# A change to a kernel

A Trainium2 kernel in Tile for eight cores. Each change is traced through the code before it is run; then its result is given, and at the end why.

## The inputs

From the reference program:

~~~python
kernel_name = 'mk_cond_seq_d2_seqx_r2_06de17'
~~~

The reference program's inputs, by name, type and shape, before any split over the cores:

~~~text
x: bfloat16 [8, 512, 512]
cond_2048: bfloat16 [8, 1024]
mask_BxSx1_fk1: bfloat16 [8, 512, 1]
L0_cond_ln_w: bfloat16 [512]
L0_cond_ln_b: bfloat16 [512]
L0_cond_Wq: bfloat16 [512, 512]
L0_cond_bq: bfloat16 [512]
L0_cond_Wk: bfloat16 [512, 512]
L0_cond_bk: bfloat16 [512]
L0_cond_Wv: bfloat16 [512, 512]
L0_cond_bv: bfloat16 [512]
L0_cond_W_emb: bfloat16 [1024, 1024]
L0_cond_b_emb: bfloat16 [1024]
L0_cond_ln2_w: bfloat16 [512]
L0_cond_ln2_b: bfloat16 [512]
L0_cond_W_out: bfloat16 [512, 512]
L0_cond_b_out: bfloat16 [512]
L1_cond_ln_g: bfloat16 [512]
L1_cond_ln_b: bfloat16 [512]
L1_cond_ada_w: bfloat16 [1536, 1024]
L1_cond_ada_b: bfloat16 [1536]
L1_cond_in_proj_w: bfloat16 [2048, 512]
L1_cond_conv_w: bfloat16 [1024, 4]
L1_cond_conv_b: bfloat16 [1024]
L1_cond_x_proj_w: bfloat16 [96, 1024]
L1_cond_dt_proj_w: bfloat16 [1024, 64]
L1_cond_dt_proj_b: bfloat16 [1024]
L1_cond_A_log: bfloat16 [1024, 16]
L1_cond_D_param: bfloat16 [1024]
L1_cond_out_proj_w: bfloat16 [512, 1024]
~~~

## The kernel

This version passes the check below.

~~~python
import concourse.bass as bass
import concourse.tile as tile
from concourse import mybir
from concourse.masks import make_identity
BF = mybir.dt.bfloat16
F32 = mybir.dt.float32
AF = mybir.ActivationFunctionType
ALU = mybir.AluOpType
AX = mybir.AxisListType
ET = mybir.EngineType
CORES = ("core_a", "core_b", "hbm")
EPS = 1e-5
N = 16
HALF = 256
NSPLIT = 3
NDA = 6
SET_EXP = "natural_log_exp_and_others"
def input_shard_spec():
    return {
        "x": (CORES, None, None),
        "cond_2048": (CORES, None),
        "mask_BxSx1_fk1": (CORES, None, None),
    }
def kernel(tc: tile.TileContext, ins: dict, outs: list) -> None:
    nc = tc.nc
    engines = {ET.Activation, ET.PE, ET.DVE, ET.Pool, ET.SP}
    with tc.sbuf_pool(name="keep", bufs=1) as keep, tc.tile_pool(name="dr", bufs=1, space=bass.MemoryType.DRAM) as dr:
        with tc.sbuf_pool(name="early", bufs=1) as early, tc.psum_pool(name="ps", bufs=8) as ps:
            with tc.manual_schedule(engines=engines):
                env = front(tc, nc, ins, keep, early, ps, dr)
        with (
            tc.sbuf_pool(name="late", bufs=1, reuse_waits="tile") as late,
            tc.psum_pool(name="ps2", bufs=1, reuse_waits="tile") as ps2,
        ):
            with tc.manual_schedule(engines=engines):
                back(tc, nc, outs[0], keep, late, ps2, dr, env)
class Env:
    pass
def front(tc, nc, ins, keep, early, ps, dr):
    V, S, G, PE, SY = nc.vector, nc.scalar, nc.gpsimd, nc.tensor, nc.sync
    def mm_tile(shape, dt=F32, name="mm"):
        return ps.tile(shape, dt, name=name, tag="mm", bufs=7)
    x_sb = early.tile([128, 4, 512], BF, name="x_sb")
    x_ap = ins["x"].rearrange("b (i p) d -> p (b i) d", p=128)
    for i in range(4):
        (SY if i % 2 == 0 else S).dma_start(out=x_sb[:, i, :], in_=x_ap[:, i, :])
    rows_a = early.tile([16, 128], BF, name="rows_a")
    def vec_rows(eng, dst, nm):
        eng.dma_start(out=dst, in_=ins[nm].rearrange("(r f) -> r f", f=128))
    def row(nm, name, eng, lo=0, hi=512):
        t = early.tile([1, hi - lo], BF, name=name)
        eng.dma_start(out=t[:], in_=ins[nm][lo:hi].rearrange("(o f) -> o f", o=1))
        return t
    def load_w(nm, eng, kt, f):
        t = early.tile([128, kt, f], BF, name="w_" + nm)
        eng.dma_start(out=t[:], in_=ins[nm].rearrange("(k p) f -> p k f", p=128))
        return t
    vec_rows(SY, rows_a[0:4, :], "L0_cond_ln_w")
    vec_rows(S, rows_a[4:8, :], "L0_cond_ln_b")
    S.preload_act_table_set(SET_EXP)
    SY.dma_start(out=rows_a[8:16, :], in_=ins["cond_2048"].rearrange("b (r f) -> (b r) f", f=128))
    wk = load_w("L0_cond_Wk", SY, 4, 512)
    kv_rows = early.tile([2, 512], BF, name="kv_rows")
    kb_rows = early.tile([2, 512], BF, name="kb_rows")
    warm = early.tile([128, 512], BF, name="warm")
    V.memset(warm[:], 0.0)
    V.memset(kv_rows[:], 1.0)
    V.memset(kb_rows[:], 1.0)
    mrow = early.tile([1, 512], BF, name="mrow")
    mcol_bf = early.tile([128, 4], BF, name="mcol_bf")
    G.dma_start(out=mrow[:], in_=ins["mask_BxSx1_fk1"].rearrange("b t o -> (b o) t"))
    G.dma_start(out=kb_rows[1:2, :], in_=ins["L0_cond_bk"].rearrange("(o f) -> o f", o=1))
    G.dma_start(out=mcol_bf[:], in_=ins["mask_BxSx1_fk1"].rearrange("b (i p) o -> p (b i o)", p=128))
    wv = load_w("L0_cond_Wv", SY, 4, 512)
    bvB = early.tile([128, 512], BF, name="bvB")
    SY.dma_start(out=bvB[:], in_=ins["L0_cond_bv"][0:512].partition_broadcast(128))
    wq = load_w("L0_cond_Wq", SY, 4, 512)
    convw = early.tile([128, 8, 4], BF, name="convw")
    SY.dma_start(out=convw[:], in_=ins["L1_cond_conv_w"].rearrange("(e p) j -> p e j", p=128))
    bq_row = row("L0_cond_bq", "bq_row", SY)
    row_specs = [("L0_cond_b_emb", 8), ("L0_cond_ln2_w", 4), ("L0_cond_ln2_b", 4), ("L1_cond_ln_g", 4),
                 ("L1_cond_ln_b", 4), ("L1_cond_ada_b", 12), ("L1_cond_conv_b", 8), ("L1_cond_D_param", 8)]
    nb = sum(r for _, r in row_specs)
    rows_b = early.tile([nb, 128], BF, name="rows_b")
    off_b, o = {}, 0
    for nm, r in row_specs:
        off_b[nm] = (o, o + r)
        o += r
    for nm, _ in row_specs:
        vec_rows(SY, rows_b[off_b[nm][0]:off_b[nm][1], :], nm)
    wemb = load_w("L0_cond_W_emb", SY, 8, 1024)
    bo_row = row("L0_cond_b_out", "bo_row", SY)
    wout0 = load_w("L0_cond_W_out", SY, 4, 512)
    alog = early.tile([128, 8, N], BF, name="alog")
    SY.dma_start(out=alog[:], in_=ins["L1_cond_A_log"].rearrange("(e p) n -> p e n", p=128))
    dtw_n = early.tile([128, 8, 64], BF, name="dtw_n")
    SY.dma_start(out=dtw_n[:], in_=ins["L1_cond_dt_proj_w"].rearrange("(e p) r -> p e r", p=128))
    dtwT = keep.tile([97, 1024], BF, name="dtwT")
    V.memset(dtwT[64:96, :], 0.0)
    SY.dma_start(out=dtwT[96:97, :], in_=ins["L1_cond_dt_proj_b"].rearrange("(o f) -> o f", o=1))
    gate_row = early.tile([1, 512], BF, name="gate_row")
    SY.dma_start(out=gate_row[:], in_=ins["L1_cond_ada_b"][1024:1536].rearrange("(o f) -> o f", o=1))
    adaT = early.tile([128, 8, 1024], BF, name="adaT")
    adaG = early.tile([128, 8, 512], BF, name="adaG")
    SY.dma_start_transpose(out=adaT[:], in_=ins["L1_cond_ada_w"][0:1024, :])
    SY.dma_start_transpose(out=adaG[:], in_=ins["L1_cond_ada_w"][1024:1536, :])
    winT = keep.tile([128, 4, 2048], BF, name="winT")
    SY.dma_start_transpose(out=winT[:, :, 0:1024], in_=ins["L1_cond_in_proj_w"][0:1024, :])
    xpT = keep.tile([128, 8, 96], BF, name="xpT")
    SY.dma_start_transpose(out=xpT[:], in_=ins["L1_cond_x_proj_w"][:, :])
    SY.dma_start_transpose(out=winT[:, :, 1024:2048], in_=ins["L1_cond_in_proj_w"][1024:2048, :])
    ident = keep.tile([128, 128], BF, name="ident")
    make_identity(nc, ident[:])
    nhalf = keep.tile([128, 4], F32, name="nhalf")
    V.memset(nhalf[:], -0.5)
    eps_c = keep.tile([128, 1], F32, name="eps_c")
    V.memset(eps_c[:], EPS)
    ones_row = early.tile([1, 128], BF, name="ones_row")
    V.memset(ones_row[:], 1.0)
    ind2 = early.tile([128, 2], BF, name="ind2")
    V.memset(ind2[:], 0.0)
    V.memset(ind2[0:64, 0:1], 1.0)
    V.memset(ind2[64:128, 1:2], 1.0)
    att_bd = early.tile([128, 4, 128], BF, name="att_bd")
    G.memset(att_bd[:], 0.0)
    mcol = early.tile([128, 4], F32, name="mcol")
    G.tensor_copy(out=mcol[:], in_=mcol_bf[:])
    G.tensor_scalar(out=kv_rows[0:1, :], in0=mrow[:], scalar1=-1.0, scalar2=1.0e6, op0=ALU.add, op1=ALU.mult)
    xin = keep.tile([128, 8, 515], BF, name="xin")
    G.memset(xin[:, :, 0:3], 0.0)
    xd = keep.tile([97, 512], BF, name="xd")
    G.memset(xd[96:97, :], 1.0)
    pw = ps.tile([128, 512], F32, name="pw", tag="pw", bufs=1)
    def fill(n):
        for _ in range(n):
            PE.matmul(pw[:, 0:448], lhsT=warm[:, 0:128], rhs=warm[:, 0:448], start=True, stop=True)
    fill(10)
    def stats(src, name):
        st = early.tile([128, 6], F32, name=name + "_st", tag="st", bufs=4)
        V.bn_stats(out=st[:], in_=src)
        mv = early.tile([128, 2], F32, name=name + "_mv", tag="mv", bufs=8)
        V.bn_aggr(out=mv[:], in_=st[:])
        return mv
    def rstd_act(mv, name):
        r = early.tile([128, 1], F32, name=name + "_r", tag="rstd", bufs=8)
        S.activation(out=r[:], in_=mv[:, 1:2], func=AF.Ln, bias=eps_c[:])
        S.activation(out=r[:], in_=r[:], func=AF.Exp, scale=-0.5)
        return r
    def rstd_pool(mv, name):
        r = early.tile([128, 1], F32, name=name + "_r", tag="rstd", bufs=8)
        V.tensor_scalar_add(out=mv[:, 1:2], in0=mv[:, 1:2], scalar1=EPS)
        G.tensor_tensor(out=r[:], in0=mv[:, 1:2], in1=nhalf[:, 0:1], op=ALU.pow)
        return r
    def hat(dst, src, mv, r):
        V.tensor_scalar(out=dst, in0=src, scalar1=mv[:, 0:1], scalar2=r[:], op0=ALU.subtract, op1=ALU.mult)
    xhat = early.tile([128, 4, 512], BF, name="xhat", tag="t2")
    xnT = early.tile([128, 4, 512], BF, name="xnT")
    pend = []
    for i in range(4):
        mv = stats(x_sb[:, i, :], f"ln1_{i}")
        pend.append((mv, rstd_act(mv, f"ln1_{i}")))
        if i >= 1:
            hat(xhat[:, i - 1, :], x_sb[:, i - 1, :], *pend[i - 1])
    hat(xhat[:, 3, :], x_sb[:, 3, :], *pend[3])
    pa = mm_tile([128, 16], BF, name="pa")
    PE.transpose(out=pa[:], in_=rows_a[:], identity=ident[0:16, 0:16])
    cols_a = keep.tile([128, 16], F32, name="cols_a")
    S.copy(out=cols_a[:], in_=pa[:])
    pts = [mm_tile([128, 512], BF, name="pt") for k in range(4)]
    for i in range(4):
        for k in range(4):
            PE.transpose(out=pts[k][:, i * 128:(i + 1) * 128], in_=xhat[:, i, k * 128:(k + 1) * 128], identity=ident[:])
        fill(3 if i < 3 else 4)
    for k in range(4):
        if k % 2 == 0:
            S.activation(out=xnT[:, k, :], in_=pts[k][:], func=AF.Identity, scale=cols_a[:, k:k + 1], bias=cols_a[:, 4 + k:5 + k])
        else:
            V.tensor_scalar(out=xnT[:, k, :], in0=pts[k][:], scalar1=cols_a[:, k:k + 1], scalar2=cols_a[:, 4 + k:5 + k],
                            op0=ALU.mult, op1=ALU.add)
    cnd = cols_a[:, 8:16]
    sg = keep.tile([128, 8], F32, name="sg")
    S.activation(out=sg[:], in_=cnd, func=AF.Exp, scale=-1.0)
    V.tensor_scalar_add(out=sg[:], in0=sg[:], scalar1=1.0)
    V.reciprocal(out=sg[:], in_=sg[:])
    sc_bf = keep.tile([128, 8], BF, name="sc_bf")
    V.tensor_tensor(out=sc_bf[:], in0=cnd, in1=sg[:], op=ALU.mult)
    dw = keep.tile([128, 8, 4, 128], BF, name="dw")
    dD = keep.tile([128, 8, 128], BF, name="dD")
    def conv_diag(e):
        G.tensor_tensor(out=dw[:, e], in0=ident[:].unsqueeze(1).to_broadcast([128, 4, 128]),
                        in1=convw[:, e, :].unsqueeze(2).to_broadcast([128, 4, 128]), op=ALU.mult)
    ek = early.tile([128, 4, 512], BF, name="ek", tag="t1")
    ksum = keep.tile([128, 4], F32, name="ksum")
    for j in range(4):
        pk = mm_tile([128, 512], name="pk")
        for k in range(4):
            PE.matmul(pk[:], lhsT=wk[:, k, j * 128:(j + 1) * 128], rhs=xnT[:, k, :], start=(k == 0), stop=False)
        PE.matmul(pk[:], lhsT=kb_rows[:, j * 128:(j + 1) * 128], rhs=kv_rows[:], start=False, stop=True)
        nm = early.tile([128, 1], F32, name="nm", tag="nm", bufs=4)
        V.tensor_reduce(out=nm[:], in_=pk[:], axis=AX.X, op=ALU.max, negate=True)
        S.activation(out=ek[:, j, :], in_=pk[:], func=AF.Exp, bias=nm[:], accum_out=ksum[:, j:j + 1])
    sc_rep = early.tile([128, 8, 128], BF, name="sc_rep")
    v_sb = early.tile([128, 4, 512], BF, name="v_sb")
    def values(i):
        pv = mm_tile([128, 512], name="pv")
        for k in range(4):
            PE.matmul(pv[:], lhsT=xnT[:, k, i * 128:(i + 1) * 128], rhs=wv[:, k, :], start=(k == 0), stop=(k == 3))
        V.tensor_tensor(out=v_sb[:, i, :], in0=pv[:], in1=bvB[:], op=ALU.add)
    ekT = early.tile([128, 4, 512], BF, name="ekT")
    def keys_t(i):
        pt = mm_tile([128, 512], BF, name="pt")
        for j in range(4):
            PE.transpose(out=pt[:, j * 128:(j + 1) * 128], in_=ek[:, j, i * 128:(i + 1) * 128], identity=ident[:])
        S.activation(out=ekT[:, i, :], in_=pt[:], func=AF.Copy, scale=mcol[:, i:i + 1])
    eq = early.tile([128, 4, 512], BF, name="eq", tag="t3")
    eqT = early.tile([128, 4, 512], BF, name="eqT")
    def queries(i):
        pq = mm_tile([128, 512], name="pq")
        for k in range(4):
            PE.matmul(pq[:], lhsT=xnT[:, k, i * 128:(i + 1) * 128], rhs=wq[:, k, :], start=(k == 0), stop=False)
        PE.matmul(pq[:], lhsT=ones_row[:], rhs=bq_row[:], start=False, stop=True)
        qm = early.tile([128, 8], F32, name="qm", tag="qm", bufs=2)
        pq3 = pq[:].rearrange("p (h d) -> p h d", d=64)
        V.tensor_reduce(out=qm[:], in_=pq3, axis=AX.X, op=ALU.max)
        qs = early.tile([128, 8, 64], F32, name="qs", tag="f32tmp", bufs=4)
        V.tensor_tensor(out=qs[:], in0=pq3, in1=qm[:].unsqueeze(2).to_broadcast([128, 8, 64]), op=ALU.subtract)
        S.activation(out=eq[:, i, :], in_=qs[:].rearrange("p h d -> p (h d)"), func=AF.Exp)
    def normalize(i):
        qsum = early.tile([128, 8], F32, name="qsum", tag="qsum", bufs=2)
        eq3 = eq[:, i, :].rearrange("p (h d) -> p h d", d=64)
        V.tensor_reduce(out=qsum[:], in_=eq3, axis=AX.X, op=ALU.add)
        V.reciprocal(out=qsum[:], in_=qsum[:])
        G.tensor_tensor(out=eq3, in0=eq3, in1=qsum[:].unsqueeze(2).to_broadcast([128, 8, 64]), op=ALU.mult)
    def queries_t(i):
        pt = mm_tile([128, 512], BF, name="pt")
        for j in range(4):
            PE.transpose(out=pt[:, j * 128:(j + 1) * 128], in_=eq[:, i, j * 128:(j + 1) * 128], identity=ident[:])
        S.copy(out=eqT[:, :, i * 128:(i + 1) * 128], in_=pt[:].rearrange("p (j t) -> p j t", j=4))
    for e in range(6):
        conv_diag(e)
    values(0)
    queries(0)
    for i in range(4):
        keys_t(i)
    values(1)
    queries(1)
    normalize(0)
    G.tensor_copy(out=sc_rep[:], in_=sc_bf[:].unsqueeze(2).to_broadcast([128, 8, 128]))
    conv_diag(6)
    values(2)
    queries(2)
    normalize(1)
    conv_diag(7)
    values(3)
    queries_t(0)
    queries(3)
    queries_t(1)
    normalize(2)
    rk = keep.tile([128, 4], F32, name="rk")
    V.reciprocal(out=rk[:], in_=ksum[:])
    patt = mm_tile([128, 4, 128], name="patt")
    for j in range(4):
        for i in range(4):
            PE.matmul(patt[:, j, :], lhsT=ekT[:, i, j * 128:(j + 1) * 128], rhs=v_sb[:, i, j * 128:(j + 1) * 128],
                      start=(i == 0), stop=(i == 3))
    for lo in (0, 64):
        V.tensor_tensor(out=att_bd[lo:lo + 64, :, lo:lo + 64], in0=patt[lo:lo + 64, :, lo:lo + 64],
                        in1=rk[lo:lo + 64, :].unsqueeze(2).to_broadcast([64, 4, 64]), op=ALU.mult)
    normalize(3)
    pb = mm_tile([128, nb], BF, name="pb")
    PE.transpose(out=pb[:], in_=rows_b[:], identity=ident[0:nb, 0:nb])
    cols_b = keep.tile([128, nb], F32, name="cols_b")
    S.copy(out=cols_b[:], in_=pb[:])
    def colb(nm, a=0, b=None):
        lo, hi = off_b[nm]
        return cols_b[:, lo + a:(hi if b is None else lo + b)]
    def g_add1(ap):
        G.tensor_scalar(out=ap, in0=ap, scalar1=1.0, scalar2=1.0, op0=ALU.add, op1=ALU.mult)
    pe_ = pw[:, 448:456]
    for m in range(8):
        for k in range(8):
            PE.matmul(pe_[:, m:m + 1], lhsT=wemb[:, k, m * 128:(m + 1) * 128], rhs=sc_bf[:, k:k + 1],
                      start=(k == 0), stop=(k == 7))
    emb = keep.tile([128, 8], F32, name="emb")
    s2 = keep.tile([128, 4], F32, name="s2")
    b2 = keep.tile([128, 4], F32, name="b2")
    V.tensor_tensor(out=emb[:], in0=pe_, in1=colb("L0_cond_b_emb"), op=ALU.add)
    g_add1(emb[:, 0:4])
    G.tensor_tensor(out=s2[:], in0=emb[:, 0:4], in1=colb("L0_cond_ln2_w"), op=ALU.mult)
    G.tensor_tensor(out=b2[:], in0=emb[:, 0:4], in1=colb("L0_cond_ln2_b"), op=ALU.mult)
    G.tensor_tensor(out=b2[:], in0=b2[:], in1=emb[:, 4:8], op=ALU.add)
    yhat = early.tile([128, 4, 512], BF, name="yhat", tag="t2")
    yns = {}
    def attend(i, rstd):
        py = mm_tile([128, 512], name="py")
        for j in range(4):
            PE.matmul(py[:, j * 128:(j + 1) * 128], lhsT=eqT[:, j, i * 128:(i + 1) * 128], rhs=att_bd[:, j, :],
                      start=True, stop=True)
        mv = stats(py[:], f"ln2_{i}")
        yns[i] = (py[:], mv, rstd(mv, f"ln2_{i}"))
    Aneg = keep.tile([128, 8, N], F32, name="Aneg")
    S.activation(out=Aneg[:], in_=alog[:], func=AF.Exp)
    G.tensor_tensor(out=dD[:], in0=ident[:].unsqueeze(1).to_broadcast([128, 8, 128]),
                    in1=colb("L1_cond_D_param").unsqueeze(2).to_broadcast([128, 8, 128]), op=ALU.mult)
    queries_t(2)
    attend(0, rstd_act)
    attend(1, rstd_act)
    fill(2)
    queries_t(3)
    S.preload_act_table_set("silu_and_others")
    hat(yhat[:, 0, :], *yns[0])
    hat(yhat[:, 1, :], *yns[1])
    attend(2, rstd_pool)
    fill(3)
    attend(3, rstd_pool)
    hat(yhat[:, 2, :], *yns[2])
    hat(yhat[:, 3, :], *yns[3])
    x1 = keep.tile([128, 4, 512], F32, name="x1")
    x1h = early.tile([128, 4, 512], BF, name="x1h", tag="t1")
    hT = early.tile([128, 4, 512], BF, name="hT", tag="t3")
    xn3T = keep.tile([128, 4, 512], BF, name="xn3T")
    pos, x1s = {}, {}
    def resid_start(i):
        pos[i] = mm_tile([128, 512], name="po")
        PE.matmul(pos[i][:], lhsT=ident[:], rhs=x_sb[:, i, :], start=True, stop=False)
        PE.matmul(pos[i][:], lhsT=ones_row[:], rhs=bo_row[:], start=False, stop=False)
    def hidden(hf):
        pt = mm_tile([128, 4, HALF], BF, name="pt")
        for k in range(4):
            for q in range(2):
                i = 2 * hf + q
                PE.transpose(out=pt[:, k, q * 128:(q + 1) * 128], in_=yhat[:, i, k * 128:(k + 1) * 128], identity=ident[:])
        for k in range(4):
            S.activation(out=hT[:, k, hf * HALF:(hf + 1) * HALF], in_=pt[:, k, :], func=AF.Silu,
                         scale=s2[:, k:k + 1], bias=b2[:, k:k + 1])
    def resid(i):
        po = pos[i]
        for k in range(4):
            PE.matmul(po[:], lhsT=hT[:, k, i * 128:(i + 1) * 128], rhs=wout0[:, k, :], start=False, stop=(k == 3))
        mv = stats(po[:], f"ln3_{i}")
        x1s[i] = (mv, rstd_pool(mv, f"ln3_{i}"))
    def x1hat(i):
        mv, r = x1s[i]
        if i % 2 == 0:
            hat(x1h[:, i, :], pos[i][:], mv, r)
        else:
            nmr = early.tile([128, 1], F32, name="nmr", tag="nmr", bufs=2)
            G.tensor_scalar(out=nmr[:], in0=mv[:, 0:1], scalar1=r[:], scalar2=-1.0, op0=ALU.mult, op1=ALU.mult)
            S.activation(out=x1h[:, i, :], in_=pos[i][:], func=AF.Identity, scale=r[:], bias=nmr[:])
    def keep_x1(i):
        S.copy(out=x1[:, i, :], in_=pos[i][:])
    s3 = keep.tile([128, 4], F32, name="s3")
    b3 = keep.tile([128, 4], F32, name="b3")
    def modulate(hf):
        pt = mm_tile([128, 4, HALF], BF, name="pt")
        for k in range(4):
            for q in range(2):
                i = 2 * hf + q
                PE.transpose(out=pt[:, k, q * 128:(q + 1) * 128], in_=x1h[:, i, k * 128:(k + 1) * 128], identity=ident[:])
        return pt
    def modulate_evac(hf, pt, both):
        tsl = slice(hf * HALF, (hf + 1) * HALF)
        for k in range(4):
            if both and k % 2 == 0:
                S.activation(out=xn3T[:, k, tsl], in_=pt[:, k, :], func=AF.Identity, scale=s3[:, k:k + 1], bias=b3[:, k:k + 1])
            else:
                V.tensor_scalar(out=xn3T[:, k, tsl], in0=pt[:, k, :], scalar1=s3[:, k:k + 1], scalar2=b3[:, k:k + 1],
                                op0=ALU.mult, op1=ALU.add)
    gate = keep.tile([128, 512], BF, name="gate")
    pg = pos["g"] = mm_tile([128, 512], name="pg")
    def gate_part(lo, hi):
        for k in range(lo, hi):
            PE.matmul(pg[:], lhsT=sc_rep[:, k, :], rhs=adaG[:, k, :], start=(k == 0), stop=False)
        if hi == 8:
            PE.matmul(pg[:], lhsT=ones_row[:], rhs=gate_row[:], start=False, stop=True)
    hidden(0)
    resid_start(0)
    resid_start(1)
    pad = pw[:, 456:464]
    for m in range(8):
        for k in range(8):
            PE.matmul(pad[:, m:m + 1], lhsT=adaT[:, k, m * 128:(m + 1) * 128], rhs=sc_bf[:, k:k + 1],
                      start=(k == 0), stop=(k == 7))
    hidden(1)
    resid(0)
    resid(1)
    resid_start(2)
    resid_start(3)
    ada = keep.tile([128, 8], F32, name="ada")
    V.tensor_tensor(out=ada[:], in0=pad, in1=colb("L1_cond_ada_b", 0, 8), op=ALU.add)
    g_add1(ada[:, 4:8])
    G.tensor_tensor(out=s3[:], in0=ada[:, 4:8], in1=colb("L1_cond_ln_g"), op=ALU.mult)
    G.tensor_tensor(out=b3[:], in0=ada[:, 4:8], in1=colb("L1_cond_ln_b"), op=ALU.mult)
    G.tensor_tensor(out=b3[:], in0=b3[:], in1=ada[:, 0:4], op=ALU.add)
    x1hat(0)
    x1hat(1)
    resid(2)
    resid(3)
    gate_part(0, 8)
    u = keep.tile([128, 8, 512], BF, name="u")
    sz = keep.tile([128, 8, 512], BF, name="sz")
    B_t = keep.tile([128, 4, N], BF, name="B_t")
    def in_proj(alloc, e2, hf, eng):
        t0 = hf * HALF
        pi = alloc([128, 2, HALF], name="pi")
        for q in range(2):
            e = 2 * e2 + q
            for k in range(4):
                PE.matmul(pi[:, q, :], lhsT=winT[:, k, e * 128:(e + 1) * 128], rhs=xn3T[:, k, t0:t0 + HALF],
                          start=(k == 0), stop=(k == 3))
        dst = xin[:, 2 * e2:2 * e2 + 2, 3 + t0:3 + t0 + HALF]
        if eng is V:
            return [("V", lambda: V.tensor_copy(out=dst, in_=pi[:]))]
        return [("S", lambda: S.copy(out=dst, in_=pi[:]))]
    def conv(alloc, e2, hf, func):
        t0 = hf * HALF
        pc = alloc([128, 2, HALF], name="pc")
        for q in range(2):
            e = 2 * e2 + q
            for j in range(4):
                PE.matmul(pc[:, q, :], lhsT=dw[:, e, j, :], rhs=xin[:, e, t0 + j:t0 + j + HALF],
                          start=(j == 0), stop=(j == 3))
        return [("S", lambda e=2 * e2 + q, q=q: S.activation(
            out=u[:, e, t0:t0 + HALF], in_=pc[:, q, :], func=func, bias=colb("L1_cond_conv_b", e, e + 1))) for q in range(2)]
    def z_proj(alloc, e2, hf, func):
        t0 = hf * HALF
        pz = alloc([128, 2, HALF], name="pz")
        for q in range(2):
            e = 2 * e2 + q
            for k in range(4):
                PE.matmul(pz[:, q, :], lhsT=winT[:, k, 1024 + e * 128:1024 + (e + 1) * 128], rhs=xn3T[:, k, t0:t0 + HALF],
                          start=(k == 0), stop=(k == 3))
        return [("S", lambda: S.activation(out=sz[:, 2 * e2:2 * e2 + 2, t0:t0 + HALF], in_=pz[:], func=func))]
    def x_proj(alloc, hf):
        t0 = hf * HALF
        px = alloc([96, HALF], name="px")
        for e in range(8):
            PE.matmul(px[:], lhsT=xpT[:, e, :], rhs=u[:, e, t0:t0 + HALF], start=(e == 0), stop=(e == 7))
        return [("V", lambda: V.tensor_copy(out=xd[0:96, t0:t0 + HALF], in_=px[:]))]
    def b_cols(alloc, hf):
        pB = alloc([128, 2, 32], BF, name="pB")
        for q in range(2):
            tb = 2 * hf + q
            PE.transpose(out=pB[:, q, :], in_=xd[64:96, tb * 128:(tb + 1) * 128], identity=ident[64:96, 64:96])
        return [("V", lambda: V.tensor_copy(out=B_t[:, 2 * hf:2 * hf + 2, :], in_=pB[:, :, 0:16]))]
    def run(fs):
        for _, f in fs:
            f()
    pm = modulate(0)
    modulate_evac(0, pm, True)
    x1hat(2)
    run(in_proj(mm_tile, 0, 0, V))
    run(in_proj(mm_tile, 1, 0, S))
    x1hat(3)
    G.tensor_scalar(out=Aneg[:], in0=Aneg[:], scalar1=-1.0, scalar2=1.0, op0=ALU.mult, op1=ALU.mult)
    run(conv(mm_tile, 0, 0, AF.Silu))
    keep_x1(0)
    V.tensor_copy(out=gate[:], in_=pg[:])
    run(in_proj(mm_tile, 2, 0, V))
    run(conv(mm_tile, 1, 0, AF.Silu))
    keep_x1(1)
    run(in_proj(mm_tile, 3, 0, V))
    run(conv(mm_tile, 2, 0, AF.Silu))
    run(conv(mm_tile, 3, 0, AF.Silu))
    pdw = mm_tile([64, 1024], BF, name="pdw")
    for e in range(8):
        PE.transpose(out=pdw[:, e * 128:(e + 1) * 128], in_=dtw_n[:, e, :], identity=ident[:])
    V.tensor_copy(out=dtwT[0:64, :], in_=pdw[:])
    keep_x1(2)
    keep_x1(3)
    run(z_proj(mm_tile, 0, 0, AF.Silu))
    run(z_proj(mm_tile, 1, 0, AF.Silu))
    run(x_proj(mm_tile, 0))
    dt_sb = keep.tile([128, 8, 512], F32, name="dt_sb")
    def dt_proj(alloc, e2, hf):
        t0 = hf * HALF
        pd = alloc([128, 2, HALF], name="pd")
        for q in range(2):
            e = 2 * e2 + q
            PE.matmul(pd[:, q, :], lhsT=dtwT[:, e * 128:(e + 1) * 128], rhs=xd[:, t0:t0 + HALF], start=True, stop=True)
        return [("S", lambda: S.activation(out=dt_sb[:, 2 * e2:2 * e2 + 2, t0:t0 + HALF], in_=pd[:], func=AF.Softplus))]
    env = Env()
    env.__dict__.update({k: v for k, v in locals().items() if k != "env"})
    env.cscr = [dr.tile([N, HALF], BF, name=f"cscr{hf}") for hf in range(2)]
    SY.dma_start(out=env.cscr[0][:], in_=xd[80:96, 0:HALF])
    run(b_cols(mm_tile, 0))
    pm = modulate(1)
    S.preload_act_table_set("softplus")
    for e2 in range(4):
        run(dt_proj(mm_tile, e2, 0))
    S.preload_act_table_set(SET_EXP)
    modulate_evac(1, pm, False)
    return env
def back(tc, nc, out, keep, late, ps, dr, env):
    V, S, G, PE, SY = nc.vector, nc.scalar, nc.gpsimd, nc.tensor, nc.sync
    ident, xd, B_t, Aneg, dt_sb, u, sz, dD, gate, x1 = (
        getattr(env, k) for k in ("ident", "xd", "B_t", "Aneg", "dt_sb", "u", "sz", "dD", "gate", "x1"))
    def mm_tile(shape, dt=F32, name="mm"):
        return ps.tile(shape, dt, name=name, tag="mm", bufs=3)
    dB = late.tile([128, 4, N, 128], BF, name="dB")
    Cb = late.tile([128, N, 512], BF, name="Cb")
    dA_bufs = [late.tile([128, 1024], F32, name=f"dA{r}") for r in range(NDA)]
    yz = late.tile([128, 8, 512], BF, name="yz")
    hl = late.tile([128, 8, N], BF, name="hl")
    cw = late.tile([128, 8, N], BF, name="cw")
    ex0 = late.tile([128, 8, N], F32, name="ex0")
    mine = late.tile([128, 4, 512], BF, name="mine")
    every = [late.tile([128, 8, 512], BF, name=f"every{g}")[:] for g in range(2)]
    every.insert(0, env.winT[:].rearrange("p k f -> p (k f)").rearrange("p (r f) -> p r f", r=8))
    E0 = 8 - NSPLIT
    woT = late.tile([128, 8, 512], BF, name="woT")
    for b in dA_bufs:
        G.memset(b[:].rearrange("p (n t) -> p n t", t=HALF)[:, :, 0:1], 0.0)
    def load_c(hf):
        t0 = hf * HALF
        for h in range(2):
            SY.dma_start(out=Cb[:, 8 * h:8 * h + 8, t0:t0 + HALF], in_=env.cscr[hf][8 * h:8 * h + 8, :].partition_broadcast(128))
    def diag_b(eng, tb, g):
        eng.tensor_tensor(out=dB[:, tb, 4 * g:4 * g + 4, :], in0=ident[:].unsqueeze(1).to_broadcast([128, 4, 128]),
                          in1=B_t[:, tb, 4 * g:4 * g + 4].unsqueeze(2).to_broadcast([128, 4, 128]), op=ALU.mult)
    dtuT = {}
    dtus = {}
    def make_dtu(eng, gi):
        e, t0, tl = groups[gi]
        dtu = late.tile([128, HALF], BF, name="dtu", tag="dtu", bufs=3)
        eng.tensor_tensor(out=dtu[:, 0:tl], in0=dt_sb[:, e, t0:t0 + tl], in1=u[:, e, t0:t0 + tl], op=ALU.mult)
        dtus[gi] = dtu
    def prep(gi, eng):
        e, t0, tl = groups[gi]
        dtu = dtus.pop(gi)
        ptu = mm_tile([128, HALF], BF, name="ptu")
        for q in range(tl // 128):
            PE.transpose(out=ptu[:, q * 128:(q + 1) * 128], in_=dtu[:, q * 128:(q + 1) * 128], identity=ident[:])
        t = late.tile([128, 2, 128], BF, name="dtuT", tag="dtuT", bufs=3)
        dst, src = t[:, 0:tl // 128, :], ptu[:, 0:tl].rearrange("p (a b) -> p a b", b=128)
        if eng is V:
            V.tensor_copy(out=dst, in_=src)
        else:
            S.copy(out=dst, in_=src)
        dtuT[e, t0] = t
    def carry(lo, hi):
        G.tensor_tensor(out=cw[:, lo:hi, :], in0=ex0[:, lo:hi, :], in1=hl[:, lo:hi, :], op=ALU.mult)
    def start_decay(t0):
        V.tensor_tensor(out=ex0[:], in0=Aneg[:], in1=dt_sb[:, :, t0:t0 + 1].to_broadcast([128, 8, N]), op=ALU.mult)
        S.activation(out=ex0[:], in_=ex0[:], func=AF.Exp)
    groups = [(e, 0, HALF) for e in range(8)]
    groups += [(e, HALF, HALF if e < E0 else 128) for e in range(8)]
    groups += [(e, HALF + 128, 128) for e in range(E0, 8)]
    pieces, first_piece, last_piece = [], {}, {}
    for gi, (e, t0, tl) in enumerate(groups):
        nn = 1024 // tl
        first_piece[gi] = len(pieces)
        for n0 in range(0, N, nn):
            pieces.append((gi, e, t0, tl, n0, nn))
        last_piece[gi] = len(pieces) - 1
    K = len(pieces)
    k_b = first_piece[8]
    first_small = first_piece[8 + E0]
    pbbs, hcs, pys, hs = {}, {}, {}, {}
    def exps(k):
        gi, e, t0, tl, n0, nn = pieces[k]
        da = dA_bufs[k % NDA][:].rearrange("p (n t) -> p n t", t=tl)
        if first_small <= k < first_small + NDA:
            G.memset(da[:, :, 0:1], 0.0)
        for q in range(nn):
            S.activation(out=da[:, q, 1:tl], in_=dt_sb[:, e, t0 + 1:t0 + tl], func=AF.Exp, scale=Aneg[:, e, n0 + q:n0 + q + 1])
    def bmm(k):
        gi, e, t0, tl, n0, nn = pieces[k]
        pbb = ps.tile([128, 1024], F32, name="pbb", tag="big", bufs=2)
        pbbs[k] = pbb
        pb3 = pbb[:].rearrange("p (n t) -> p n t", t=tl)
        carry = t0 > 0
        nq = nn // 2
        tb0 = t0 // 128
        for g in range(2):
            ns = slice(g * nq, (g + 1) * nq)
            for b in reversed(range(tl // 128)):
                PE.matmul(pb3[:, ns, b * 128:(b + 1) * 128], lhsT=dtuT[e, t0][:, b, :],
                          rhs=dB[:, tb0 + b, n0 + g * nq:n0 + (g + 1) * nq, :], start=True, stop=not (carry and b == 0))
            if carry:
                PE.matmul(pb3[:, ns, 0], lhsT=ident[:], rhs=cw[:, e, n0 + g * nq:n0 + (g + 1) * nq], start=False, stop=True)
    def scan(k):
        gi, e, t0, tl, n0, nn = pieces[k]
        h = late.tile([128, 1024], BF, name="h", tag="h", bufs=6)
        V.tensor_tensor_scan(out=h[:], data0=dA_bufs[k % NDA][:], data1=pbbs.pop(k)[:], initial=0.0, op0=ALU.mult, op1=ALU.add)
        h3 = h[:].rearrange("p (n t) -> p n t", t=tl)
        hc = late.tile([128, 1024], BF, name="hc", tag="hc", bufs=4)
        hcs[k] = hc[:].rearrange("p (n t) -> p n t", t=tl)
        G.tensor_tensor(out=hcs[k], in0=h3, in1=Cb[:, n0:n0 + nn, t0:t0 + tl], op=ALU.mult)
        hs[k] = h3
    def save_state(k):
        gi, e, t0, tl, n0, nn = pieces[k]
        h3 = hs.pop(k)
        if t0 + tl < 512:
            S.copy(out=hl[:, e, n0:n0 + nn], in_=h3[:, :, tl - 1])
    def ysum(k):
        gi, e, t0, tl, n0, nn = pieces[k]
        if k == first_piece[gi]:
            pys[gi] = ps.tile([128, HALF], F32, name="py", tag="py", bufs=1)
            PE.matmul(pys[gi][:, 0:tl], lhsT=dD[:, e, :], rhs=u[:, e, t0:t0 + tl], start=True, stop=False)
        py = pys[gi][:, 0:tl]
        hc = hcs.pop(k)
        for q in range(nn):
            PE.matmul(py, lhsT=ident[:], rhs=hc[:, q, :], start=False, stop=(k == last_piece[gi] and q == nn - 1))
    def gated(gi):
        e, t0, tl = groups[gi]
        V.tensor_tensor(out=yz[:, e, t0:t0 + tl], in0=pys[gi][:, 0:tl], in1=sz[:, e, t0:t0 + tl], op=ALU.mult)
    def project(i):
        po = mm_tile([128, 512], name="po2")
        for e in range(8):
            PE.matmul(po[:], lhsT=yz[:, e, i * 128:(i + 1) * 128], rhs=woT[:, e, :], start=(e == 0), stop=(e == 7))
        V.tensor_tensor(out=mine[:, i, :], in0=po[:], in1=x1[:, i, :], op=ALU.add)
    def gather(g, lo, nt):
        with tc.collective(replica_groups=[list(range(8))], shared_outs=[every[g]], sems=1) as cc:
            (recv,) = cc.sems
            cc.remote_dma_broadcast_einops(every[g], mine[:, lo:lo + nt, :].rearrange("p i d -> p (i d)"),
                                           remote_sem=recv, repeat="R p f -> S p R f")
            cc.wait_inc(recv, 16, acquire=[every[g]])
        for r in range(8):
            SY.dma_start(out=out[r, lo * 128:(lo + nt) * 128, :].rearrange("(i p) d -> p i d", p=128),
                         in_=every[g][:, r, :].rearrange("p (i d) -> p i d", d=512))
    def act_silu(parts, first=True, last=None):
        def f():
            if first:
                S.preload_act_table_set("silu_and_others")
            for ap in parts:
                S.activation(out=ap, in_=ap, func=AF.Silu)
            if last:
                S.preload_act_table_set(last)
        return f
    def dt_all():
        return [x for e2 in range(4) for x in env.dt_proj(mm_tile, e2, 1)] + [("S", lambda: S.preload_act_table_set(SET_EXP))]
    def x_rest():
        SY.dma_start(out=env.cscr[1][:], in_=xd[80:96, HALF:512])
        load_c(1)
        return env.b_cols(mm_tile, 1)
    pe_work, act_work = {}, {}
    seq = [lambda: env.in_proj(mm_tile, 0, 1, V), lambda: env.in_proj(mm_tile, 1, 1, V),
           lambda: env.in_proj(mm_tile, 2, 1, V), lambda: env.conv(mm_tile, 0, 1, AF.Identity),
           lambda: env.in_proj(mm_tile, 3, 1, V), lambda: env.conv(mm_tile, 1, 1, AF.Identity),
           lambda: env.conv(mm_tile, 2, 1, AF.Identity), lambda: env.conv(mm_tile, 3, 1, AF.Identity),
           lambda: env.z_proj(mm_tile, 2, 0, AF.Copy), lambda: env.z_proj(mm_tile, 3, 0, AF.Copy)]
    for i, f in enumerate(seq):
        pe_work[i] = f
    KS = len(seq) + 1
    act_work[KS] = [act_silu([u[:, :, HALF:512], sz[:, 4:8, 0:HALF]], last="softplus")]
    pe_work[KS + 2] = lambda: env.x_proj(mm_tile, 1)
    pe_work[KS + 4] = lambda: dt_all() + x_rest()
    for i in range(4):
        pe_work[KS + 6 + i] = lambda i=i: env.z_proj(mm_tile, i, 1, AF.Copy)
    act_work[k_b] = [act_silu([sz[:, :, HALF:512]], last=SET_EXP)]
    dve_work, pool_work = {}, {}
    for g in range(4):
        for q in range(2):
            (pool_work if q else dve_work).setdefault(KS + 7 + 2 * g, []).append(
                lambda g=g, q=q: diag_b(G if q else V, 2 + q, g))
    dve_work.setdefault(KS + 14, []).append(lambda: V.tensor_tensor(
        out=woT[:], in0=woT[:], in1=gate[:].unsqueeze(1).to_broadcast([128, 8, 512]), op=ALU.mult))
    act_work.setdefault(KS + 7, []).append(lambda: start_decay(HALF))
    pool_work.setdefault(k_b - 4, []).append(lambda: carry(0, 6))
    pool_work.setdefault(k_b + 6, []).append(lambda: carry(6, 8))
    act_work.setdefault(last_piece[15] - 3, []).append(lambda: start_decay(HALF + 128))
    for e in range(E0, 8):
        pool_work.setdefault(last_piece[e + 8] + 2, []).append(lambda e=e: carry(e, e + 1))
    due = {last_piece[gi] + 2: gi for gi in range(len(groups))}
    after = {}
    after[last_piece[7] + 4] = [lambda: project(0)]
    after[last_piece[7] + 5] = [lambda: project(1)]
    after[last_piece[7] + 7] = [lambda: gather(0, 0, 2)]
    after[last_piece[15] + 3] = [lambda: project(2), lambda: gather(1, 2, 1)]
    load_c(0)
    SY.dma_start_transpose(out=woT[:], in_=env.ins["L1_cond_out_proj_w"][:, :])
    for g in range(2):
        for tb in range(2):
            diag_b(V, tb, g)
    make_dtu(V, 0)
    for g in range(2, 4):
        for tb in range(2):
            diag_b(G, tb, g)
    prep(0, V)
    AH = NDA - 1
    for k in range(AH):
        exps(k)
    bmm(0)
    evac_act, evac = [], []
    for k in range(K + 3):
        for gi in range(1, len(groups)):
            if max(0, first_piece[gi] - 7) == k:
                make_dtu(G, gi)
            if max(0, first_piece[gi] - 3) == k:
                prep(gi, S)
        if k + 1 < K:
            bmm(k + 1)
        if 0 <= k - 2 < K:
            ysum(k - 2)
        if k + AH < K:
            exps(k + AH)
        if 0 <= k - 1 < K:
            save_state(k - 1)
        for f in evac_act:
            f()
        old, evac = evac, (pe_work[k]() if k in pe_work else [])
        evac_act = [f for eng, f in evac if eng == "S"]
        for f in act_work.get(k, []) + pool_work.get(k, []):
            f()
        if k < K:
            scan(k)
        for eng, f in old:
            if eng == "V":
                f()
        for f in dve_work.get(k, []):
            f()
        if k in due:
            gated(due[k])
        for f in after.get(k, []):
            f()
    project(3)
    gather(2, 3, 1)
~~~

## The check

Each version is built for the chip and then run in the instruction-level simulator with its race detector on. The run must end, and the outputs must be finite and agree with the reference within bounds. A version can fail by a data race, a semaphore race, a deadlock, NaN or inf, wrong values, a read of memory that it has not written, or a refusal by the build. The simulator fills memory that was never written with NaN and refuses most reads of bytes that still belong to an earlier tile. Tile gives a tile its slot at its first write; tiles of one tag take their slots in the order in which the code first writes them, while other ready work may be reordered; a deadlock over slots is found when the kernel is built.

## Change 1, to the kernel above

~~~diff
--- before.py
+++ after.py
@@ -302,19 +302,18 @@
     S.activation(out=Aneg[:], in_=alog[:], func=AF.Exp)
     G.tensor_tensor(out=dD[:], in0=ident[:].unsqueeze(1).to_broadcast([128, 8, 128]),
                     in1=colb("L1_cond_D_param").unsqueeze(2).to_broadcast([128, 8, 128]), op=ALU.mult)
-    queries_t(2)
     attend(0, rstd_act)
     attend(1, rstd_act)
-    fill(2)
-    queries_t(3)
     S.preload_act_table_set("silu_and_others")
     hat(yhat[:, 0, :], *yns[0])
     hat(yhat[:, 1, :], *yns[1])
-    attend(2, rstd_pool)
-    fill(3)
-    attend(3, rstd_pool)
-    hat(yhat[:, 2, :], *yns[2])
-    hat(yhat[:, 3, :], *yns[3])
+    pad = pw[:, 456:464]
+    for m in range(8):
+        for k in range(8):
+            PE.matmul(pad[:, m:m + 1], lhsT=adaT[:, k, m * 128:(m + 1) * 128], rhs=sc_bf[:, k:k + 1],
+                      start=(k == 0), stop=(k == 7))
+    queries_t(2)
+    fill(2)
     x1 = keep.tile([128, 4, 512], F32, name="x1")
     x1h = early.tile([128, 4, 512], BF, name="x1h", tag="t1")
     hT = early.tile([128, 4, 512], BF, name="hT", tag="t3")
@@ -367,36 +366,36 @@
                 V.tensor_scalar(out=xn3T[:, k, tsl], in0=pt[:, k, :], scalar1=s3[:, k:k + 1], scalar2=b3[:, k:k + 1],
                                 op0=ALU.mult, op1=ALU.add)
     gate = keep.tile([128, 512], BF, name="gate")
-    pg = pos["g"] = mm_tile([128, 512], name="pg")
-    def gate_part(lo, hi):
-        for k in range(lo, hi):
+    def make_gate():
+        pg = mm_tile([128, 512], name="pg")
+        for k in range(8):
             PE.matmul(pg[:], lhsT=sc_rep[:, k, :], rhs=adaG[:, k, :], start=(k == 0), stop=False)
-        if hi == 8:
-            PE.matmul(pg[:], lhsT=ones_row[:], rhs=gate_row[:], start=False, stop=True)
+        PE.matmul(pg[:], lhsT=ones_row[:], rhs=gate_row[:], start=False, stop=True)
+        V.tensor_copy(out=gate[:], in_=pg[:])
     hidden(0)
-    resid_start(0)
-    resid_start(1)
-    pad = pw[:, 456:464]
-    for m in range(8):
-        for k in range(8):
-            PE.matmul(pad[:, m:m + 1], lhsT=adaT[:, k, m * 128:(m + 1) * 128], rhs=sc_bf[:, k:k + 1],
-                      start=(k == 0), stop=(k == 7))
-    hidden(1)
-    resid(0)
-    resid(1)
-    resid_start(2)
-    resid_start(3)
+    queries_t(3)
+    attend(2, rstd_pool)
+    attend(3, rstd_pool)
+    hat(yhat[:, 2, :], *yns[2])
+    hat(yhat[:, 3, :], *yns[3])
     ada = keep.tile([128, 8], F32, name="ada")
     V.tensor_tensor(out=ada[:], in0=pad, in1=colb("L1_cond_ada_b", 0, 8), op=ALU.add)
     g_add1(ada[:, 4:8])
     G.tensor_tensor(out=s3[:], in0=ada[:, 4:8], in1=colb("L1_cond_ln_g"), op=ALU.mult)
     G.tensor_tensor(out=b3[:], in0=ada[:, 4:8], in1=colb("L1_cond_ln_b"), op=ALU.mult)
     G.tensor_tensor(out=b3[:], in0=b3[:], in1=ada[:, 0:4], op=ALU.add)
+    resid_start(0)
+    resid_start(1)
+    resid(0)
+    resid(1)
+    hidden(1)
+    resid_start(2)
+    resid_start(3)
     x1hat(0)
     x1hat(1)
+    pm = modulate(0)
     resid(2)
     resid(3)
-    gate_part(0, 8)
     u = keep.tile([128, 8, 512], BF, name="u")
     sz = keep.tile([128, 8, 512], BF, name="sz")
     B_t = keep.tile([128, 4, N], BF, name="B_t")
@@ -446,7 +445,6 @@
     def run(fs):
         for _, f in fs:
             f()
-    pm = modulate(0)
     modulate_evac(0, pm, True)
     x1hat(2)
     run(in_proj(mm_tile, 0, 0, V))
@@ -455,7 +453,6 @@
     G.tensor_scalar(out=Aneg[:], in0=Aneg[:], scalar1=-1.0, scalar2=1.0, op0=ALU.mult, op1=ALU.mult)
     run(conv(mm_tile, 0, 0, AF.Silu))
     keep_x1(0)
-    V.tensor_copy(out=gate[:], in_=pg[:])
     run(in_proj(mm_tile, 2, 0, V))
     run(conv(mm_tile, 1, 0, AF.Silu))
     keep_x1(1)
@@ -469,7 +466,6 @@
     keep_x1(2)
     keep_x1(3)
     run(z_proj(mm_tile, 0, 0, AF.Silu))
-    run(z_proj(mm_tile, 1, 0, AF.Silu))
     run(x_proj(mm_tile, 0))
     dt_sb = keep.tile([128, 8, 512], F32, name="dt_sb")
     def dt_proj(alloc, e2, hf):
@@ -490,6 +486,7 @@
         run(dt_proj(mm_tile, e2, 0))
     S.preload_act_table_set(SET_EXP)
     modulate_evac(1, pm, False)
+    make_gate()
     return env
 def back(tc, nc, out, keep, late, ps, dr, env):
     V, S, G, PE, SY = nc.vector, nc.scalar, nc.gpsimd, nc.tensor, nc.sync
@@ -522,7 +519,7 @@
     dtus = {}
     def make_dtu(eng, gi):
         e, t0, tl = groups[gi]
-        dtu = late.tile([128, HALF], BF, name="dtu", tag="dtu", bufs=3)
+        dtu = late.tile([128, HALF], BF, name="dtu", tag="dtu", bufs=4)
         eng.tensor_tensor(out=dtu[:, 0:tl], in0=dt_sb[:, e, t0:t0 + tl], in1=u[:, e, t0:t0 + tl], op=ALU.mult)
         dtus[gi] = dtu
     def prep(gi, eng):
@@ -531,7 +528,7 @@
         ptu = mm_tile([128, HALF], BF, name="ptu")
         for q in range(tl // 128):
             PE.transpose(out=ptu[:, q * 128:(q + 1) * 128], in_=dtu[:, q * 128:(q + 1) * 128], identity=ident[:])
-        t = late.tile([128, 2, 128], BF, name="dtuT", tag="dtuT", bufs=3)
+        t = late.tile([128, 2, 128], BF, name="dtuT", tag="dtuT", bufs=4)
         dst, src = t[:, 0:tl // 128, :], ptu[:, 0:tl].rearrange("p (a b) -> p a b", b=128)
         if eng is V:
             V.tensor_copy(out=dst, in_=src)
@@ -557,6 +554,8 @@
     k_b = first_piece[8]
     first_small = first_piece[8 + E0]
     pbbs, hcs, pys, hs = {}, {}, {}, {}
+    def prep_at(gi):
+        return first_piece[gi] - 6
     def exps(k):
         gi, e, t0, tl, n0, nn = pieces[k]
         da = dA_bufs[k % NDA][:].rearrange("p (n t) -> p n t", t=tl)
@@ -628,8 +627,10 @@
             if last:
                 S.preload_act_table_set(last)
         return f
-    def dt_all():
-        return [x for e2 in range(4) for x in env.dt_proj(mm_tile, e2, 1)] + [("S", lambda: S.preload_act_table_set(SET_EXP))]
+    def dt_a():
+        return [("S", lambda: S.preload_act_table_set("softplus"))] + [x for e2 in range(3) for x in env.dt_proj(mm_tile, e2, 1)]
+    def dt_b():
+        return [("A", f) for _, f in env.dt_proj(mm_tile, 3, 1)] + [("A", lambda: S.preload_act_table_set(SET_EXP))]
     def x_rest():
         SY.dma_start(out=env.cscr[1][:], in_=xd[80:96, HALF:512])
         load_c(1)
@@ -639,24 +640,26 @@
            lambda: env.in_proj(mm_tile, 2, 1, V), lambda: env.conv(mm_tile, 0, 1, AF.Identity),
            lambda: env.in_proj(mm_tile, 3, 1, V), lambda: env.conv(mm_tile, 1, 1, AF.Identity),
            lambda: env.conv(mm_tile, 2, 1, AF.Identity), lambda: env.conv(mm_tile, 3, 1, AF.Identity),
+           lambda: env.z_proj(mm_tile, 1, 0, AF.Copy),
            lambda: env.z_proj(mm_tile, 2, 0, AF.Copy), lambda: env.z_proj(mm_tile, 3, 0, AF.Copy)]
     for i, f in enumerate(seq):
         pe_work[i] = f
     KS = len(seq) + 1
-    act_work[KS] = [act_silu([u[:, :, HALF:512], sz[:, 4:8, 0:HALF]], last="softplus")]
-    pe_work[KS + 2] = lambda: env.x_proj(mm_tile, 1)
-    pe_work[KS + 4] = lambda: dt_all() + x_rest()
+    act_work[KS] = [act_silu([sz[:, 2:8, 0:HALF], u[:, :, HALF:512]], last=SET_EXP)]
+    pe_work[KS + 3] = lambda: env.x_proj(mm_tile, 1)
+    pe_work[KS + 6] = dt_a
+    pe_work[KS + 7] = lambda: dt_b() + x_rest()
     for i in range(4):
-        pe_work[KS + 6 + i] = lambda i=i: env.z_proj(mm_tile, i, 1, AF.Copy)
+        pe_work[KS + 9 + i] = lambda i=i: env.z_proj(mm_tile, i, 1, AF.Copy)
     act_work[k_b] = [act_silu([sz[:, :, HALF:512]], last=SET_EXP)]
     dve_work, pool_work = {}, {}
     for g in range(4):
         for q in range(2):
-            (pool_work if q else dve_work).setdefault(KS + 7 + 2 * g, []).append(
+            (pool_work if q else dve_work).setdefault(KS + 10 + 2 * g, []).append(
                 lambda g=g, q=q: diag_b(G if q else V, 2 + q, g))
-    dve_work.setdefault(KS + 14, []).append(lambda: V.tensor_tensor(
+    dve_work.setdefault(KS + 17, []).append(lambda: V.tensor_tensor(
         out=woT[:], in0=woT[:], in1=gate[:].unsqueeze(1).to_broadcast([128, 8, 512]), op=ALU.mult))
-    act_work.setdefault(KS + 7, []).append(lambda: start_decay(HALF))
+    act_work.setdefault(KS + 10, []).append(lambda: start_decay(HALF))
     pool_work.setdefault(k_b - 4, []).append(lambda: carry(0, 6))
     pool_work.setdefault(k_b + 6, []).append(lambda: carry(6, 8))
     act_work.setdefault(last_piece[15] - 3, []).append(lambda: start_decay(HALF + 128))
@@ -685,9 +688,9 @@
     evac_act, evac = [], []
     for k in range(K + 3):
         for gi in range(1, len(groups)):
-            if max(0, first_piece[gi] - 7) == k:
+            if max(0, first_piece[gi] - 10) == k:
                 make_dtu(G, gi)
-            if max(0, first_piece[gi] - 3) == k:
+            if max(0, prep_at(gi)) == k:
                 prep(gi, S)
         if k + 1 < K:
             bmm(k + 1)
@@ -701,6 +704,9 @@
             f()
         old, evac = evac, (pe_work[k]() if k in pe_work else [])
         evac_act = [f for eng, f in evac if eng == "S"]
+        for eng, f in evac:
+            if eng == "A":
+                f()
         for f in act_work.get(k, []) + pool_work.get(k, []):
             f()
         if k < K:
~~~

### Trace

**Step 1. Hunks in order.**
- Front, attention tail: `queries_t(2)`, `queries_t(3)`, `attend(2)` and `attend(3)` move later. The `pad` matmuls into `pw[:, 456:464]` move earlier.
- `gate_part` becomes `make_gate`, with its own `mm` tile. `hidden(0)` now precedes `queries_t(3)`, and the residual order changes.
- `modulate(0)` moves ahead of `resid(2)`. The gate copy and `z_proj(1, 0)` leave the front, and `make_gate()` runs last.
- Back: tags `dtu` and `dtuT` go from 3 to 4 buffers. `prep` goes to `first_piece - 6`, `make_dtu` to `first_piece - 10`.
- `dt_all` splits into `dt_a` and `dt_b`, with a new evacuation mark "A". `seq` has 11 entries, so `KS` is 12, and the offsets change.

**Step 2. `pad` earlier.** Does a later `fill` spoil it? `fill(2)` writes `pw[:, 0:448]` with `start=True`. The Trainium skill's PSUM page states that this clears written-bits over the bank, not data. Each column's eight `pad` matmuls run contiguously, and every group has ended before `fill(2)`. No later `fill` exists. V reads `pad` into `ada` afterwards, and the same-tile dependency orders it. The `pe_` read by V precedes in code and is a read of the same tile and bank, so the tracker serialises it.

**Step 3. Tag `t3`.** `eq` and `hT` share `tag="t3"` in `early`, `bufs=1`. `hT` is first written by S in `hidden(0)`, yet `queries_t(3)` still reads `eq[:, 3, ...]` later in code. Does the single slot make a cycle?
- S `hidden(0)` Silu needs `eq` released, which needs the PE transposes of `queries_t(3)`.
- Those follow, on PE, `fill(2)` and the transposes of `hidden(0)`. The latter need `yhat` 0 and 1 (V) and an `mm` slot.
- They also need `normalize(3)` on G, which comes much earlier, and one more `mm` slot.

Slots then: `py` 0 and 1 are freed by `stats` and `hat`; the `pt` of `queries_t(2)` is freed by `S.copy`, which precedes the Silu on S; the `pt` of `hidden(0)` is held. At most a few of seven are held, so PE proceeds without S's Silu. The edge goes S to PE only; no edge returns.

Does the builder accept a first write that stands in code before the old tile's last reader? The before version's `dt_all() + x_rest()` writes four `pd` tiles and `pB` into three `mm` slots on PE, while the S and V readers are emitted in the next iteration. That construction has the same form, in a different pool. The printed code does not show how the builder treats it; the stated rule gives the slot at first write and reports only a real cycle, and none is present. This remains the main residual risk.

**Step 4. Rest of the attention and residual order.** `attend(2)` and `attend(3)` read `eqT` columns from `queries_t(2)` and `queries_t(3)`, both earlier. `hat` 2 and 3 precede `hidden(1)`. `resid(0)` and `resid(1)` read `hT` columns 0 to 255 from `hidden(0)`; `resid(2)` and `resid(3)` follow `hidden(1)`. `modulate(0)` reads `x1h` 0 and 1, written by `x1hat(0)` and `x1hat(1)` just before. Those need only `resid(0)`, `resid(1)` and `rstd_pool`, so PE waiting there does not block its own producers. `s3` and `b3` are complete before `modulate_evac`.

**Step 5. `mm` slots, seven in the front.** Held until `keep_x1`: `po` 0 to 3. Adding `pm` makes five, leaving two for `pi` and `pc`. Formerly `pg` was held too, so pressure falls. `make_gate` comes when the `po` tiles are gone, with `pm` and `pd` evacuated in code before it. `gate` is written by V there, and `back` reads it at `KS + 17`. `sc_rep`, `adaG` and `gate_row` are in `early`, still open.

**Step 6. Activation sets.** `rstd_act` (Ln, Exp) and `Aneg` precede the silu preload; afterwards `rstd_pool` is used, on V and G. In `back`, silu at 12 ends with `SET_EXP`. `dt_a` is emitted at 18 and its S list runs at 19: softplus preload, then three Softplus. In the same iteration `dt_b` emits its matmuls and its "A" list: the fourth Softplus, then `SET_EXP`. That order holds on S.

**Step 7. Schedule of the second half, KS = 12.**
- `conv(3, 1)` is index 7, evacuated at 8. `z_proj` 1, 2, 3 are at 8, 9, 10, evacuated by 11.
- Silu at 12 covers `sz[:, 2:8, 0:HALF]`. `z_proj(0, 0)` in the front covers e = 0 and 1. The first consumer of e = 2 is `gated(2)`, due 11 + 2 = 13, emitted after 12.
- `x_proj(1)` at 15, V copy at 16; `dt_a` at 18 reads `xd`.
- `x_rest` at 19; `B_t` copied at 20; `diag_b` at 22, 24, 26, 28; the first `bmm(32)` is at 31.
- `make_dtu(8)` at 32 − 10 = 22, after `dt_sb` is complete at 19 and `u` at 12. `start_decay(HALF)` is also at 22.
- `exps(32)` at 27. `z_proj` second half at 21 to 24, evacuated by 25, silu at 32, `gated(8)` due 37. `winT` is overwritten by the gather at 38.

Every producer stands before its consumer.

**Step 8. `dtuT`, four slots.** First pieces: 4·gi up to gi = 12 (48), then 52, 54, 56, 58, 60, 62; K = 64.
- First: gi = 1, `max(0, -2)` gives 0, live 0 and 1.
- Middle: gi = 6 at k = 18; `bmm(19)` still uses gi = 4, so live 4, 5, 6.
- gi = 15 at 50: `bmm(51)` uses 12, so live 12 to 15, four.
- gi = 16 at 52: `bmm(53)` uses 13, so 13 to 16, four. gi = 18 at 56: 15 to 18, four.

It fits exactly. `dtu` is made four iterations before its `prep`; at k = 46 gi 13 is prepped before 15 is made, so about three are live.

**Step 9. Back `mm`, three slots.** At 18 `prep(6)` takes one, copied by S at once; `dt_a` takes three. At 19 the S list reads those three before `dt_b` and `pB` are written. PE may pause, while S needs only matmuls already issued. No cycle.

**Step 10. Space.** `late` in bytes: 16384 + 16384 + 24576 + 8192 + 1024 + 4096 + 16384 + 8192 + 2048 + 2048 + 12288 + 8192 = 119808. `keep` is about 87200. The total of about 207000 is under about 208 KiB. `early` is unchanged.

**Step 11. Forecast.** No fault was followed to a failure. The riskiest new access is S's write of `hT` in the slot of `eq` before `queries_t(3)` in code. It closes because `queries_t(3)`'s `PE.transpose` waits on nothing from that write. A build-time slot deadlock is the only serious alternative. A pass is expected.

Verdict before the run: it passes the check (chance of passing: 73 in 100).

### Result

The version passed the check.

## Why change 1 passed

A near version deadlocked:

~~~text
concourse.bass_interp.DeadlockException: Deadlock detected!
Tile ptu_1560 (needed by I-1561, InstMatmult from kernel.py::530) is waiting for a slot of tag 'mm' of pool 'ps2' (bufs=3); all of that tag's slots are held by pd_1546, pd_1549, pd_1552.
If the tiles on a line above must be live at the same time, raise bufs= for their tag or give some of them another tag.
Core 0, ins I-1562, InstMatmult from kernel.py::530 deadlocked waiting for instruction I-1561, InstMatmult from kernel.py::530 to start in instruction I-1562
Core 0, ins I-1564, InstTensorCopy from kernel.py::536 deadlocked waiting for instruction I-1561, InstMatmult from kernel.py::530 to complete in instruction I-1564
[cut]
~~~

From that version to this one:

~~~diff
--- before.py
+++ after.py
@@ -648,17 +648,17 @@
     act_work[KS] = [act_silu([sz[:, 2:8, 0:HALF], u[:, :, HALF:512]], last=SET_EXP)]
     pe_work[KS + 3] = lambda: env.x_proj(mm_tile, 1)
-    pe_work[KS + 5] = dt_a
-    pe_work[KS + 6] = lambda: dt_b() + x_rest()
+    pe_work[KS + 6] = dt_a
+    pe_work[KS + 7] = lambda: dt_b() + x_rest()
     for i in range(4):
-        pe_work[KS + 8 + i] = lambda i=i: env.z_proj(mm_tile, i, 1, AF.Copy)
+        pe_work[KS + 9 + i] = lambda i=i: env.z_proj(mm_tile, i, 1, AF.Copy)
     act_work[k_b] = [act_silu([sz[:, :, HALF:512]], last=SET_EXP)]
     dve_work, pool_work = {}, {}
     for g in range(4):
         for q in range(2):
-            (pool_work if q else dve_work).setdefault(KS + 9 + 2 * g, []).append(
+            (pool_work if q else dve_work).setdefault(KS + 10 + 2 * g, []).append(
                 lambda g=g, q=q: diag_b(G if q else V, 2 + q, g))
-    dve_work.setdefault(KS + 16, []).append(lambda: V.tensor_tensor(
+    dve_work.setdefault(KS + 17, []).append(lambda: V.tensor_tensor(
         out=woT[:], in0=woT[:], in1=gate[:].unsqueeze(1).to_broadcast([128, 8, 512]), op=ALU.mult))
-    act_work.setdefault(KS + 9, []).append(lambda: start_decay(HALF))
+    act_work.setdefault(KS + 10, []).append(lambda: start_decay(HALF))
     pool_work.setdefault(k_b - 4, []).append(lambda: carry(0, 6))
     pool_work.setdefault(k_b + 6, []).append(lambda: carry(6, 8))
~~~

The easiest place to break was the three `mm` slots of `ps2` around `dt_a`. It fills all three with `pd` tiles, and its Softplus readers are emitted only in the next iteration, in `for f in evac_act:`. `prep` runs at the top of an iteration, and takes an `mm` slot for `ptu` before that.

`return first_piece[gi] - 6` puts `prep` at 2, 6, 10, 14, 18, 22 while pieces come in fours. With `KS` 12, `pe_work[KS + 6] = dt_a` emits the `pd` tiles at 18, after `prep(6)`, and S evacuates them at 19, where no `prep` falls. At 19 that evacuation also stands before `dt_b` and `pB`. The next `prep`, of group 7, is at 22.

The near version had `pe_work[KS + 5] = dt_a`: emitted at 17, evacuated at 18. There `prep(6)` came first, and its `S.copy` stands on S ahead of the Softplus reads. So `ptu` waits for a `pd`, the `pd` wait for S, and S waits for `ptu`. The message names `ptu_1560` waiting with the slots held by `pd_1546, pd_1549, pd_1552`; I-1564, waiting for I-1561, is that copy: counted from the hunk header `+528` of change 1, whose first line is the `ptu` tile, line 530 is the `PE.transpose` of `prep` and line 536 its `S.copy(out=dst, in_=src)`. The deciding rule, first writes of a tag in code order with too few slots while `manual_schedule` keeps S in its written order, comes from the stated slot rule, the code and the message.

On a chip. No chip run of this version is shown, and a pass in the simulator leaves that open.

The trace in hindsight. Step 9 decided it: `prep(6)` before `dt_a` at 18, and S reading the three tiles at 19 before new ones are written. It did not say that no `prep` falls at 19, the fact that separates the two versions, and step 11 ranked the `hT` slot as riskier.

Step 1, "The gate copy and `z_proj(1, 0)` leave the front": false for the gate copy, which `make_gate()` still runs at the end of `front`, as step 5 says. Step 8, "made four iterations before its `prep`": false for group 1 (both at 0) and group 2 (made at 0, `prep` at 2). Step 4, "need only": `x1hat(1)` also needs `nmr` from G, and `x1h` the `t1` slot of `ek`.

The `late` sum, 119808, recounts correctly. Step 3 left the builder's treatment of `hT` in the slot of `eq` open; the pass settles that it was accepted here.

To carry over. When a software-pipelined loop moves work that fills every slot of a tag and is evacuated one iteration later, list the iterations in which another user of that tag is emitted before the evacuation, and check that none is the evacuating one.
